# Transformer block: gated cross-attention, self-attention, mixture-of-experts feed-forward

A Trainium2 kernel in raw Bass, and a series of changes to it. Each change is traced through the code, then its result is given.

The kernel handles NB = 4 blocks of L = 256 rows and unrolls everything into one Python list, `order`, of named stages and numbered slots `("a", i)`, which every engine but sync follows, each issuing its own part of a stage. Self-attention works on `q_st` and `k_st`, three-slot stacks: partitions 0 to 63 hold high and low parts of the projections, brought in by `stack` DMAs from `split`, and the partitions from 64 up hold pick rows in `k_st` and the negated row maxima in `q_st`. In slot n the tensor engine computes the scores `("max", n)`, and 12 slots later `("exp", n)`, in which the maximum is already subtracted. The eight PSUM banks are shared through `place`, with `filled` and `emptied` counting fills and releases of each bank. Ordering between engines and DMAs comes from explicit semaphores; `stacked`, `padded` and the `ld_` semaphores count DMAs by 16.

## The inputs

The reference program's inputs, by name, type and shape:

~~~text
x: float32 [4, 256, 128]
ctx_768: float32 [4, 512, 96]
g_xattn: float32 [1]
g_ffn: float32 [1]
L0_xattn_Wq: float32 [128, 128]
L0_xattn_bq: float32 [128]
L0_xattn_Wk: float32 [96, 128]
L0_xattn_bk: float32 [128]
L0_xattn_Wv: float32 [96, 128]
L0_xattn_bv: float32 [128]
L0_ffn_norm1_w: float32 [128]
L0_ffn_norm2_w: float32 [128]
L0_ffn_wq: float32 [128, 128]
L0_ffn_wk: float32 [128, 128]
L0_ffn_wv: float32 [128, 128]
L0_ffn_wo: float32 [128, 128]
L0_ffn_router_w: float32 [128, 8]
L0_ffn_sh_gate: float32 [128, 256]
L0_ffn_sh_up: float32 [128, 256]
L0_ffn_sh_down: float32 [256, 128]
L0_ffn_e_gate: float32 [8, 128, 256]
L0_ffn_e_up: float32 [8, 128, 256]
L0_ffn_e_down: float32 [8, 256, 128]
~~~

## The kernel

This version passes the check below. Parts that the changes do not touch are left out, as marked.

~~~python
from contextlib import ExitStack
import concourse.bass as bass
from concourse import mybir
ALU = mybir.AluOpType
ACT = mybir.ActivationFunctionType
AX_X = mybir.AxisListType.X
F32 = mybir.dt.float32
F32R = mybir.dt.float32r
I32 = mybir.dt.int32
P = 128
LN_EPS = 1e-5
RMS_EPS = 1e-6
LAG = 12
PV_LAG = LAG + 2
NSTACK = 3
M_STEPS = [("mT0", 8, 8), ("mT1", 16, 16)]
C_STEPS = [("uT0", 30, 30), ("uT1", 31, 31), ("cT", 33, 33), ("wo", 35, 35), ("square", 36, 36), ("h2", 37, 37),
           ("h2T", 40, 40), ("router", 42, 42)]
ROUTE_STEPS = [("route_exp1", 42, 42), ("route_top", 44, 44), ("route_exp2", 44, 44), ("route_weights", 45, 45)]
FIRST_STEPS = """f0 g0 xn0 f1 z0 q0 g1 s0 xn1 s1 p0 f2 q1 o0 p1 s2 g2 o1 s3 n0 p2 xn2 h0 o2 k0 p3 t0
                 q2 o3 s4 n1 w0 f3 s5 h1 p4 k1""".split()
MIXED_STEPS = {0: "g3 o4", 1: "p5 xn3", 2: "o5", 3: "q3 n2", 4: "s6", 5: "s7", 6: "h2", 7: "p6 w1", 8: "k2 o6 m0", 9: "p7",
               10: "o7", 11: "n3 m1", 13: "h3", 15: "k3 m2 m3", 18: "m4", 27: "c3", 31: "w2", 42: "m5 m6 m7 m8", 47: "w3"}
BANKS = {"turn": (0, 1, 6), "proj": (2, 3, 7), "sum": (4, 5), "misc": (4, 5)}
EARLY_AT = {47: 1, 62: 1}
EARLY_FROM, EARLY_EVERY = 64, 2
WARM = 11
NEP = 6
NRAW = 2
def bank_uses(kinds, uses):
    place, taken, count = {}, {}, {}
    for n, (kind, use) in enumerate(uses):
        bank = min(kinds[kind], key=lambda i: taken.get(i, i - 8))
        place[use] = (bank, count.get(bank, 0))
        taken[bank], count[bank] = n, count.get(bank, 0) + 1
    return place
def flamingo_block(nc, x_tiles, ctx_T, attn_w, ffn_w, expert_w, out, NB, L):
    D = x_tiles.shape[2]
    KROWS, _, LK = ctx_T.shape
    KD = attn_w.shape[1] - 3 * D - 3
    DC = KD - 1
    NEXP, _, EW = expert_w.shape
    NE = NEXP - 1
    FF = EW // 3
    NT = NB * L // P
    TB = L // P
    KC = LK // P
    DH = 8
    NH = D // DH
    NQ = NH // 4
    SCALE_X = float(D) ** -0.5
    SCALE_H = float(DH) ** -0.5
    NHEADS = NB * NH
    NG = NH // 2
    NSEL = 64 + NH
    groups = [range(0, 2), range(2, NB)]
    def step_of(text):
        return text.rstrip("0123456789"), int(text.lstrip("abcdefghijklmnopqrstuvwxyz"))
    fill_at, read_at = {}, {}
    for b in range(NB):
        steps = M_STEPS + C_STEPS + (ROUTE_STEPS if b % 2 else [])
        for step, fill, read in steps:
            fill_at.setdefault(16 * b + fill, []).append((step, b))
            read_at.setdefault(16 * b + read, []).append((step, b))
    SLOTS_A = max(read_at) + 1
    dense = [(0, 0), (0, 1)] + [(e, b) for b in range(2) for e in range(1, NEXP)]
    dense += [(e, b) for b in range(2, NB) for e in range(NEXP)]
    ND = len(dense)
    last_exp = SLOTS_A
    order = [step_of(text) for text in FIRST_STEPS]
    begun = 0
    tanh_items = []
    def item(n):
        return [("up", n)] + ([("down", n - 1)] if n else [])
    for i in range(SLOTS_A):
        order.append(("a", i))
        order += [step_of(text) for text in MIXED_STEPS.get(i, "").split()]
        if i in EARLY_AT or i >= EARLY_FROM and (i - EARLY_FROM) % EARLY_EVERY == 0:
            order += item(begun)
            if i <= last_exp:
                tanh_items.append(begun)
            begun += 1
# ... lines 83 to 86 left out
    for stage, i in order:
# ... lines 88 to 103 left out
        if stage == "a":
            if i < NHEADS:
                uses.append(("turn", ("max", i)))
            if 0 <= i - LAG < NHEADS:
                uses.append(("proj", ("exp", i - LAG)))
            if 0 <= i - PV_LAG < NHEADS and (i - PV_LAG) % 4 == 3:
                uses.append(("sum", ("pv", (i - PV_LAG) // 4)))
            for step, b in fill_at.get(i, []):
# ... lines 112 to 121 left out
    with ExitStack() as ctx:
        def sb(name, shape, dt=F32):
            return ctx.enter_context(nc.sbuf_tensor(name, shape, dt))
        def sem(name):
            return ctx.enter_context(nc.semaphore(name))
        banks = [ctx.enter_context(nc.psum_tensor(f"bank{i}", [P, 512], F32)) for i in range(8)]
        filled = [sem(f"filled{i}") for i in range(8)]
        emptied = [sem(f"emptied{i}") for i in range(8)]
        ident = sb("ident", [P, P])
        tg = sb("tg", [P, 2])
        attn_s = sb("attn_s", [P, 3 * D + KD + 3])
# ... lines 133 to 159 left out
        ms2 = sb("ms2", [P, NT])
        split = sb("split", [P, 2, 2, 2, L], F32R)
        vh = sb("vh", [P, 2 * TB, NH, 32])
        q_st = sb("q_st", [P, NSTACK, NG, L], F32R)
        k_st = sb("k_st", [P, NSTACK, NH, L], F32R)
        h2hl = split[:].rearrange("p n h q s -> p (n h q s)").rearrange("p (h s) -> p h s", h=2)
        h2hi, h2lo = h2hl[:, 0], h2hl[:, 1]
        mxs = sb("mxs", [P, 2, TB, NSEL])
        ep = sb("ep", [P, NEP, TB, L])
        u = early[:, 2 * NB * LK:2 * NB * LK + NQ * L].rearrange("p (g s) -> p g s", g=NQ)
        rden = sb("rden", [P, TB, NH])
        cn = sb("cn", [P, TB, NH, DH])
        cT = sb("cT", [D, L])
        h2 = sb("h2", [P, TB, D])
        h2T = early[:, 2 * NB * LK + NQ * L:2 * NB * LK + NQ * L + 2 * L].rearrange("p (n s) -> p n s", n=2)
        rt = sb("rt", [P, 12, NT, NE])
# ... lines 176 to 179 left out
        down_s = sb("down_s", [P, 2, NEXP * D])
        whi, wlo = sb("whi", [D, NEXP * 2 * FF], F32R), sb("wlo", [D, NEXP * 2 * FF], F32R)
        warm = whi[:, (NEXP - 1) * 2 * FF:]
        ld_x = [sem(f"ld_x{i}") for i in range(2)]
        ld_ctx = [sem(f"ld_ctx{i}") for i in range(2)]
        ld_attn, ld_ffn = sem("ld_attn"), sem("ld_ffn")
        ld_raw, ld_down = [sem(f"ld_raw{e}") for e in range(NRAW)], [sem(f"ld_down{e}") for e in range(NEXP)]
        out_stored = sem("out_stored")
        pool_step, dve_step = sem("pool_step"), sem("dve_step")
        ident_ready, tg_ready, xb_ready = sem("ident_ready"), sem("tg_ready"), sem("xb_ready")
        router_ready, vh_ready, mxs_ready = sem("router_ready"), sem("vh_ready"), sem("mxs_ready")
        pads_ready, picks_ready = sem("pads_ready"), sem("picks_ready")
        padded = [sem(f"padded{s}") for s in range(NSTACK)]
        stacked = [sem(f"stacked{b}") for b in range(NB)]
        xn_ready, hs_ready, hi_ready = sem("xn_ready"), sem("hs_ready"), sem("hi_ready")
        nb_ready = sem("nb_ready")
        norm1_in, norm1_out, norm2_in, norm2_out, norm3_out = (
            sem("norm1_in"), sem("norm1_out"), sem("norm2_in"), sem("norm2_out"), sem("norm3_out"))
        ms2_ready, h2_ready, h2s_ready, w_split = sem("ms2_ready"), sem("h2_ready"), sem("h2s_ready"), sem("w_split")
        tanh_ready, warm_ready, bqk_ready = sem("tanh_ready"), sem("warm_ready"), sem("bqk_ready")
        route_in, route_exp = sem("route_in"), sem("route_exp")
        def b_of(use):
            return banks[place[use][0]]
        def may_fill(eng, use):
            bank, before = place[use]
            if before:
                eng.wait_ge(emptied[bank], before)
        def full(use):
            return filled[place[use][0]]
        def is_full(eng, use):
            bank, before = place[use]
            eng.wait_ge(filled[bank], before + 1)
        def free(use):
            return emptied[place[use][0]]
        def is_read(eng, use):
            bank, before = place[use]
            eng.wait_ge(emptied[bank], before + 1)
        def k_slot(h):
            return (h % 2) * NG + h // 2
        block = ctx.enter_context(nc.Block())
        def load_expert(sp, e):
            if e >= NRAW:
                sp.wait_ge(w_split, e - NRAW + 1)
            sp.dma_start(raw[:, e % NRAW].rearrange("p k f -> p (k f)"),
                         expert_w[e, :, 0:2 * FF]).then_inc(ld_raw[e % NRAW], 16)
            sp.dma_start(down_s[:, :, e * D:(e + 1) * D],
                         expert_w[e, :, 2 * FF:3 * FF].rearrange("p (f d) -> p f d", f=2)).then_inc(ld_down[e], 16)
        def stack(eng, b, heads):
            s = b % NSTACK
            eng.wait_ge(hi_ready, b + 1)
            is_read(eng, ("qk2", b))
            if b >= NSTACK:
                is_full(eng, ("exp", NH * (b - NSTACK + 1) - 1))
            for p in heads:
                for a in range(2):
                    for c in range(2):
                        r = 32 * p + 16 * a + 8 * c
                        for qk, part, stack in ((0, a, q_st[r:r + 8, s]), (1, c, k_st[r:r + 8, s, p * NG:(p + 1) * NG])):
                            rows = split[64 * p:64 * p + 64, b % 2, part, qk, :].bitcast(F32)
                            eng.dma_start(stack.bitcast(F32), rows).then_inc(stacked[b], 16)
        def copy_pads(sp, s):
            words, maxima = k_st[:].bitcast(F32), q_st[:].bitcast(F32)
            sp.dma_start(words[0:32, s, NG:], words[0:32, 0, NG:]).then_inc(padded[s], 16)
            sp.dma_start(words[32:64, s, :NG], words[32:64, 0, :NG]).then_inc(padded[s], 16)
            sp.dma_start(words[64:NSEL, s], words[64:NSEL, 0]).then_inc(padded[s], 16)
            sp.dma_start(maxima[64:NSEL, s], maxima[64:NSEL, 0]).then_inc(padded[s], 16)
        @block.sync
        def _(sp):
            sp.dma_start(attn_s[:], attn_w).then_inc(ld_attn, 16)
            sp.dma_start(xs[:, 0:4], x_tiles[:, 0:4]).then_inc(ld_x[0], 16)
            sp.dma_start(ctxT[:, 0:1], ctx_T[:, 0:1]).then_inc(ld_ctx[0], 16)
            sp.dma_start(xs[:, 4:8], x_tiles[:, 4:8]).then_inc(ld_x[1], 16)
            sp.dma_start(ctxT[:, 1:4], ctx_T[:, 1:4]).then_inc(ld_ctx[1], 16)
            sp.dma_start(ffn_s[:], ffn_w).then_inc(ld_ffn, 16)
            for e in range(NRAW):
                load_expert(sp, e)
            sp.wait_ge(picks_ready, 2)
            sp.wait_ge(pads_ready, 1)
            for b in range(1, NSTACK):
                copy_pads(sp, b)
            stack(sp, 0, (0, 1))
            for b in range(1, NSTACK):
                stack(sp, b, (0, 1))
            for e in range(NRAW, 5):
                load_expert(sp, e)
            stack(sp, NSTACK, (0, 1))
            for e in range(5, NEXP):
                load_expert(sp, e)
            for b in range(NB):
                is_read(sp, ("down", max(n for n, it in enumerate(dense) if it[1] == b)))
                sp.dma_start(out[:, TB * b:TB * (b + 1)], x1[:, TB * b:TB * (b + 1)]).then_inc(out_stored, 16)
            sp.wait_ge(out_stored, 16 * NB)
        @block.gpsimd
        def _(pool):
            done = [0]
            def step(ins):
                done[0] += 1
                ins.then_inc(pool_step, 1)
                pool.wait_ge(pool_step, done[0])
            step(nc.gpsimd.memset(ident[:], 0.0))
            nc.gpsimd.affine_select(out=ident[:], in_=ident[:], compare_op=ALU.not_equal, fill=1.0, base=0,
                                    pattern=[[-1, P]], channel_multiplier=1).then_inc(ident_ready, 1)
            step(nc.gpsimd.memset(neg_half[:], -0.5))
            nc.gpsimd.memset(router_pad[:], 0.0).then_inc(pool_step, 1)
            for i in range(NE):
                last = nc.gpsimd.memset(widx[:, i:i + 1], float(NE - i))
            last.then_inc(pool_step, 1)
            done[0] += 2
            pool.wait_ge(ident_ready, 1)
            pool.wait_ge(pool_step, done[0])
            def norm1(b):
                ts = slice(b * TB, (b + 1) * TB)
                pool.wait_ge(norm1_in, b + 1)
                nc.gpsimd.tensor_tensor(small[:, 8, ts], small[:, 0, ts], neg_half[:, 0], ALU.pow).then_inc(norm1_out, 1)
            def norm2(b):
                ts = slice(b * TB, (b + 1) * TB)
                pool.wait_ge(norm2_in, b + 1)
                nc.gpsimd.tensor_tensor(small[:, 5:7, ts], small[:, 3:5, ts], neg_half[:], ALU.pow).then_inc(norm2_out, 1)
            def norm3(b):
                ts = slice(b * TB, (b + 1) * TB)
                pool.wait_ge(ms2_ready, TB * (b + 1))
                step(nc.gpsimd.tensor_scalar(small[:, 7, ts], ms2[:, ts], RMS_EPS, None, ALU.add))
                nc.gpsimd.tensor_tensor(small[:, 11, ts], small[:, 7, ts], neg_half[:, 0], ALU.pow).then_inc(norm3_out, 1)
            def clear_pads(s):
                words = k_st[:, s].bitcast(F32)
                step(nc.gpsimd.memset(words[0:32, NG:], 0.0))
                step(nc.gpsimd.memset(words[32:64, :NG], 0.0))
                nc.gpsimd.memset(q_st[64:NSEL, s].bitcast(F32), 0.0).then_inc(pads_ready, 1)
                pool.wait_ge(pads_ready, s + 1)
            def clear_maxima(b):
                is_full(pool, ("exp", NH * (b - NSTACK + 1) - 1))
                pool.wait_ge(w_split, 5)
                nc.gpsimd.memset(q_st[64:NSEL, b % NSTACK].bitcast(F32), 0.0).then_inc(pads_ready, 1)
                pool.wait_ge(pads_ready, b - NSTACK + 2)
            def add_bias(b):
                pool.wait_ge(ld_x[b // 2], 16)
                pool.wait_ge(xn_ready, b + 1)
                xb = xs[:, b * TB:(b + 1) * TB, :]
                nc.gpsimd.tensor_tensor(xb, xb, bv_row.unsqueeze(1).broadcast_to([P, TB, D]),
                                        ALU.add).then_inc(xb_ready, 1)
            def split_weights(e):
                pool.wait_ge(ld_raw[e % NRAW], 16 * (e // NRAW + 1))
                if e == NEXP - 1:
                    is_full(pool, ("fold", 0))
                ws = slice(e * 2 * FF, (e + 1) * 2 * FF)
                words = raw[:, e % NRAW].rearrange("p k f -> p (k f)")
                step(nc.gpsimd.tensor_copy(whi[:, ws], words))
                nc.gpsimd.tensor_tensor(wlo[:, ws], words, whi[:, ws].bitcast(F32), ALU.subtract).then_inc(w_split, 1)
            def split_h2(b):
                is_read(pool, ("h2T", b))
                if b == 0:
                    pool.wait_ge(stacked[2], 256)
                    pool.wait_ge(stacked[3], 256)
                hs = slice(b * L, (b + 1) * L)
                step(nc.gpsimd.tensor_copy(h2hi[:, hs], h2T[:, b % 2, :]))
                nc.gpsimd.tensor_tensor(h2lo[:, hs], h2T[:, b % 2, :], h2hi[:, hs].bitcast(F32),
                                        ALU.subtract).then_inc(h2s_ready, 1)
            def tables():
                nc.gpsimd.memset(mxs[:], 0.0).then_inc(mxs_ready, 1)
                step(nc.gpsimd.memset(vh[:], 0.0))
                nc.gpsimd.memset(vh[:, :, :, DH:DH + 1], 1.0).then_inc(vh_ready, 1)
                pool.wait_ge(ld_ffn, 16)
                nc.gpsimd.tensor_copy(router_pad[:, 0:NE], router_s).then_inc(router_ready, 1)
            for stage, i in order:
                if stage == "f":
                    norm1(i)
                elif stage == "g":
                    if i == 0:
                        pool.wait_ge(ld_attn, 16)
                        pool.wait_ge(tg_ready, 1)
                        step(nc.gpsimd.tensor_scalar(bv_row, bv_row, tg[:, 0:1], None, ALU.mult))
                    add_bias(i)
                elif stage == "o" and i % TB == TB - 1:
                    norm2(i // TB)
                elif stage == "z":
                    pool.wait_ge(norm1_out, 2)
                    pool.wait_ge(xb_ready, 1)
                    clear_pads(i)
                elif stage == "t":
                    tables()
                elif stage == "m":
                    split_weights(i)
                elif stage == "c":
                    clear_maxima(i)
                elif stage == "a":
                    for kind, b in read_at.get(i, []):
                        if kind == "square":
                            norm3(b)
                        if kind == "h2T":
                            split_h2(b)
        @block.scalar
        def _(act):
            act.wait_ge(ld_attn, 16)
            nc.scalar.activation(tg[:], gates, ACT.Tanh).then_inc(tg_ready, 1)
            is_full(act, ("fold", 0))
            nc.scalar.copy(bqk_s[:], b_of(("fold", 0))[0:KD, P:P + 1]).then_inc(bqk_ready, 1)
            nc.scalar.copy(Wqk_s[:], b_of(("fold", 0))[:, 0:KD]).then_inc(free(("fold", 0)), 1)
            def copy_picks(s):
                picks = ident[64:NSEL, 64:64 + NH].rearrange("r (g p) -> r p g", p=2)
                for p in range(2):
                    nc.scalar.copy(k_st[64:NSEL, s, p * NG:(p + 1) * NG, :],
                                   picks[:, p].unsqueeze(2).broadcast_to([NH, NG, L])).then_inc(picks_ready, 1)
            act.wait_ge(ident_ready, 1)
            copy_picks(0)
            def v_out(b):
                is_full(act, ("v", b))
                nc.scalar.copy(vx[:, b * KC:(b + 1) * KC, :].rearrange("p c d -> p (c d)"),
                               b_of(("v", b))[:]).then_inc(free(("v", b)), 1)
            def x_exp(i):
                act.wait_ge(nb_ready, i + 1)
                if i >= 2:
                    is_full(act, ("pT", i - 2))
                nc.scalar.activation(probs[:, i % 2, :], b_of(("s", i))[:], ACT.Exp, bias=small[:, 1, i:i + 1],
                                     scale=SCALE_X, accum_out=small[:, 2, i:i + 1]).then_inc(free(("s", i)), 1)
            def x_turned(i):
                is_full(act, ("pT", i))
                if i >= 2:
                    is_full(act, ("o", i - 2))
                nc.scalar.copy(probsT[:, i % 2].rearrange("p c t -> p (c t)"),
                               b_of(("pT", i))[:]).then_inc(free(("pT", i)), 1)
            def h_turned(b):
                is_full(act, ("hT", b))
                if b == 0:
                    act.wait_ge(ld_ffn, 16)
                nc.scalar.activation(xnT[:, b, :], b_of(("hT", b))[:, 0:L], ACT.Copy, scale=n1_s).then_inc(free(("hT", b)), 1)
            def qk_split(b):
                is_full(act, ("qk2", b))
                if b >= 2:
                    act.wait_ge(stacked[b - 2], 256)
                nc.scalar.copy(split[:, b % 2, 0].rearrange("p q s -> p (q s)"),
                               b_of(("qk2", b))[:]).then_inc(hi_ready, 1)
            def v_split(b):
                is_full(act, ("v2", b))
                if b == 0:
                    act.wait_ge(vh_ready, 1)
                if b >= 2:
                    is_full(act, ("pv", NQ * (b - 1) - 1))
                nc.scalar.copy(vh[:, b % 2 * TB:(b % 2 + 1) * TB, :, 0:DH],
                               b_of(("v2", b))[:, 0:TB * D].rearrange("p (t h d) -> p t h d", t=TB, h=NH)
                               ).then_inc(free(("v2", b)), 1)
            def misc(step, b):
                if step in ("mT0", "mT1"):
                    half = int(step[2])
                    use = ("mT", b, half)
                    is_full(act, use)
                    if b == 0 and half == 0:
                        for i in range(1, NSTACK):
                            act.wait_ge(padded[i], 64)
                    rows = b_of(use)[64:NSEL, 0:L].unsqueeze(1).broadcast_to([NH, NG // 2, L])
                    nc.scalar.mul(q_st[64:NSEL, b % NSTACK, 4 * half:4 * half + 4, :], rows, -1.0).then_inc(free(use), 1)
                if step == "cT":
                    is_full(act, ("cT", b))
                    nc.scalar.copy(cT[:], b_of(("cT", b))[:, 0:L]).then_inc(free(("cT", b)), 1)
                if step == "square":
                    is_read(act, ("wo", b))
                    if b >= 1:
                        is_full(act, ("h2T", b - 1))
                    for j in range(TB):
                        i = b * TB + j
                        last = nc.scalar.activation(h2[:, j, :], y[:, i, :], ACT.Square, scale=float(D) ** -0.5,
                                                    accum_out=ms2[:, i:i + 1])
                        last.then_inc(ms2_ready, 1)
# ... lines 442 to 455 left out
            def a_slot(slot):
                n = slot - LAG
                if 0 <= n < NHEADS:
                    is_full(act, ("exp", n))
                    if n >= NEP:
# ... lines 461 to 463 left out
                n = slot - PV_LAG - 1
                if 0 <= n < NHEADS and n % 4 == 3:
                    g = n // 4
                    is_full(act, ("pv", g))
# ... lines 468 to 473 left out
            def dense_up(n):
                is_full(act, ("gate", n))
                if n >= 2:
                    is_read(act, ("up", n - 2))
                if n in tanh_items:
                    nc.scalar.activation(silu[:, n % 2], b_of(("gate", n))[:], ACT.Tanh, scale=0.5).then_inc(tanh_ready, 1)
                else:
                    nc.scalar.activation(silu[:, n % 2], b_of(("gate", n))[:],
                                         ACT.Silu).then_inc(free(("gate", n)), 1)
            for stage, i in order:
                if stage == "q":
                    v_out(i)
                elif stage == "s":
                    x_exp(i)
                elif stage == "p":
                    x_turned(i)
                elif stage == "h":
                    h_turned(i)
                elif stage == "k":
                    qk_split(i)
                elif stage == "w":
                    v_split(i)
                elif stage == "a":
                    a_slot(i)
                elif stage == "up":
                    dense_up(i)
        @block.vector
        def _(dve):
            done = [0]
            def step(ins):
                done[0] += 1
                ins.then_inc(dve_step, 1)
                dve.wait_ge(dve_step, done[0])
            def norm_stats(k, b, src):
                for i in range(b * TB, (b + 1) * TB):
                    last = nc.vector.bn_stats(bn6[:, k, i, :], src[:, i, :])
                    last.then_inc(dve_step, 1)
                done[0] += TB
                dve.wait_ge(dve_step, done[0])
                for i in range(b * TB, (b + 1) * TB):
                    last = nc.vector.bn_aggr(mv[:, k, i, :], bn6[:, k, i, :])
                    last.then_inc(dve_step, 1)
                done[0] += TB
                dve.wait_ge(dve_step, done[0])
            def first_stats(b):
                dve.wait_ge(ld_x[b // 2], 16)
                norm_stats(0, b, xs)
                ts = slice(b * TB, (b + 1) * TB)
                nc.vector.tensor_scalar(small[:, 0, ts], mv[:, 0, ts, 1], LN_EPS, None, ALU.add).then_inc(norm1_in, 1)
            def first_norm(b):
                dve.wait_ge(norm1_out, b + 1)
                for i in range(b * TB, (b + 1) * TB):
                    last = nc.vector.tensor_scalar(y[:, i, :], xs[:, i, :], mv[:, 0, i, 0:1], small[:, 8, i:i + 1],
                                                   ALU.subtract, ALU.mult)
                last.then_inc(xn_ready, 1)
            def xn_turn(b):
                is_full(dve, ("xnT", b))
                nc.vector.tensor_copy(xnT[:, b, :], b_of(("xnT", b))[:, 0:L]).then_inc(free(("xnT", b)), 1)
            def q_bias(b):
                if b == 0:
                    dve.wait_ge(bqk_ready, 1)
                is_full(dve, ("q", b))
                nc.vector.tensor_scalar(qT[0:KD, b, :], b_of(("q", b))[0:KD, 0:L], bqk_s[:], None,
                                        ALU.add).then_inc(free(("q", b)), 1)
            def second_stats(b):
                ts = slice(b * TB, (b + 1) * TB)
                norm_stats(1, b, x1)
                step(nc.vector.tensor_scalar(small[:, 3, ts], mv[:, 1, ts, 1], LN_EPS, None, ALU.add))
                step(nc.vector.reciprocal(small[:, 0, ts], small[:, 3, ts]))
                step(nc.vector.tensor_tensor(small[:, 4, ts], mv[:, 1, ts, 1], small[:, 0, ts], ALU.mult))
                nc.vector.tensor_scalar(small[:, 4, ts], small[:, 4, ts], RMS_EPS, None, ALU.add).then_inc(norm2_in, 1)
            def second_norm(b):
                dve.wait_ge(norm2_out, b + 1)
                for i in range(b * TB, (b + 1) * TB):
                    last = nc.vector.tensor_scalar(y[:, i, :], x1[:, i, :], mv[:, 1, i, 0:1], small[:, 5, i:i + 1],
                                                   ALU.subtract, ALU.mult)
                    last.then_inc(dve_step, 1)
                done[0] += TB
                dve.wait_ge(dve_step, done[0])
                for i in range(b * TB, (b + 1) * TB):
                    last = nc.vector.tensor_scalar(xs[:, i, :], y[:, i, :], small[:, 6, i:i + 1], None, ALU.mult)
                last.then_inc(hs_ready, 1)
            def x_max(i):
                is_full(dve, ("s", i))
                step(nc.vector.reduce_max(small[:, 7, i:i + 1], b_of(("s", i))[:], AX_X))
                nc.vector.tensor_scalar(small[:, 1, i:i + 1], small[:, 7, i:i + 1], -SCALE_X, None,
                                        ALU.mult).then_inc(nb_ready, 1)
            def x_out(i):
# ... lines 562 to 565 left out
                step(nc.vector.tensor_scalar(small[:, 10, i:i + 1], small[:, 9, i:i + 1], tg[:, 0:1], None, ALU.mult))
                dve.wait_ge(xb_ready, i // TB + 1)
                is_full(dve, ("o", i))
                nc.vector.scalar_tensor_tensor(out=x1[:, i, :], in0=b_of(("o", i))[:, 0:D],
# ... lines 570 to 575 left out
            def qk_rest(b):
                dve.wait_ge(hi_ready, b + 1)
                is_full(dve, ("qk2", b))
                nc.vector.tensor_tensor(split[:, b % 2, 1].rearrange("p q s -> p (q s)"), b_of(("qk2", b))[:],
                                        split[:, b % 2, 0].rearrange("p q s -> p (q s)").bitcast(F32),
                                        ALU.subtract).then_inc(free(("qk2", b)), 1)
# ... lines 582 to 585 left out
                def spread(col):
                    return rs[:, col, ts].unsqueeze(2).broadcast_to(wide)
# ... lines 588 to 682 left out
            def dense_down(n):
                e, b = dense[n]
                is_full(dve, ("down", n))
                for j in range(TB):
                    i = TB * b + j
                    c = tg[:, 1:2] if e == 0 else cw[:, i, e - 1:e]
                    last = nc.vector.scalar_tensor_tensor(out=x1[:, i, :], in0=b_of(("down", n))[:, j * D:(j + 1) * D],
                                                          scalar=c, in1=x1[:, i, :], op0=ALU.mult, op1=ALU.add)
                last.then_inc(free(("down", n)), 1)
                is_read(dve, ("down", n))
# ... lines 693 to 717 left out
        def _(pe):
            def written(use):
                is_read(pe, use)
            def xn_turn(b):
                pe.wait_ge(xn_ready, b + 1)
                may_fill(pe, ("xnT", b))
                for j in range(TB):
                    last = pe.transpose(b_of(("xnT", b))[:, j * P:(j + 1) * P], y[:, b * TB + j, :], ident[:])
                last.then_inc(full(("xnT", b)), 1)
# ... lines 727 to 739 left out
            def x_scores(i):
                b = i // TB
                if i % TB == 0:
                    written(("q", b))
                may_fill(pe, ("s", i))
                pe.matmul(b_of(("s", i))[:], qT[0:KD, b, (i % TB) * P:(i % TB + 1) * P], ctxT[0:KD, b, :],
                          start=True, stop=True).then_inc(full(("s", i)), 1)
            def x_turn(i):
                written(("s", i))
                may_fill(pe, ("pT", i))
                for c in range(KC):
                    last = pe.transpose(b_of(("pT", i))[:, c * P:(c + 1) * P], probs[:, i % 2, c * P:(c + 1) * P], ident[:])
                last.then_inc(full(("pT", i)), 1)
            def x_out(i):
                written(("pT", i))
                written(("v", i // TB))
                may_fill(pe, ("o", i))
                for c in range(KC):
                    last = pe.matmul(b_of(("o", i))[:, 0:D], probsT[:, i % 2, c, :], vx[:, (i // TB) * KC + c, :],
                                     start=(c == 0), stop=(c == KC - 1))
                last.then_inc(full(("o", i)), 1)
            def h_turn(b):
                pe.wait_ge(hs_ready, b + 1)
                may_fill(pe, ("hT", b))
                for j in range(TB):
                    last = pe.transpose(b_of(("hT", b))[:, j * P:(j + 1) * P], xs[:, b * TB + j, :], ident[:])
                last.then_inc(full(("hT", b)), 1)
            def qk_proj(b):
                written(("hT", b))
                if b == 0:
                    pe.wait_ge(ld_ffn, 16)
                may_fill(pe, ("qk2", b))
                for i in range(2):
                    last = pe.matmul(b_of(("qk2", b))[:, i * L:(i + 1) * L], wqk[:, i, :], xnT[:, b, :],
                                     start=True, stop=True)
                last.then_inc(full(("qk2", b)), 1)
            def v2_proj(b):
                written(("hT", b))
                may_fill(pe, ("v2", b))
                for j in range(TB):
                    last = pe.matmul(b_of(("v2", b))[:, j * D:(j + 1) * D], xnT[:, b, j * P:(j + 1) * P], wv_s,
                                     start=True, stop=True)
                last.then_inc(full(("v2", b)), 1)
            def misc(step, b):
                if step in ("mT0", "mT1"):
                    half = int(step[2])
                    use = ("mT", b, half)
                    is_read(pe, ("max", NH * b + 8 * half + 7))
                    may_fill(pe, use)
                    for j in range(TB):
                        last = pe.transpose(b_of(use)[0:NSEL, j * P:(j + 1) * P], mxs[:, half, j, :], ident[:])
                    last.then_inc(full(use), 1)
                if step in ("uT0", "uT1"):
                    j = int(step[2])
                    is_read(pe, ("pv", NQ * (b + 1) - 1))
                    may_fill(pe, ("uT", b, j))
                    for g in range(NQ):
                        last = pe.transpose(b_of(("uT", b, j))[:, g * P:(g + 1) * P], u[:, g, j * P:(j + 1) * P],
                                            ident[:])
                    last.then_inc(full(("uT", b, j)), 1)
                if step == "cT":
# ... lines 801 to 803 left out
                    for j in range(TB):
                        last = pe.transpose(b_of(("cT", b))[:, j * P:(j + 1) * P], cn[:, j].rearrange("p h d -> p (h d)"),
                                            ident[:])
                    last.then_inc(full(("cT", b)), 1)
                if step == "wo":
# ... lines 809 to 814 left out
                if step == "h2T":
                    pe.wait_ge(h2_ready, b + 1)
                    may_fill(pe, ("h2T", b))
                    for j in range(TB):
                        last = pe.transpose(b_of(("h2T", b))[:, j * P:(j + 1) * P], h2[:, j, :], ident[:])
                    last.then_inc(full(("h2T", b)), 1)
                if step == "router":
                    is_read(pe, ("h2T", b))
                    if b == 0:
                        pe.wait_ge(router_ready, 1)
                    may_fill(pe, ("router", b))
                    for j in range(TB):
                        last = pe.matmul(b_of(("router", b))[:, j * P:(j + 1) * P], h2T[:, b % 2, j * P:(j + 1) * P],
                                         router_pad[:], start=True, stop=True)
                    last.then_inc(full(("router", b)), 1)
            def a_slot(slot):
                n = slot
                if n < NHEADS:
                    b, h = n // NH, n % NH
                    if n == 0:
                        pe.wait_ge(picks_ready, 2)
                    if h == 0:
                        if 1 <= b < NSTACK:
                            pe.wait_ge(padded[b], 64)
                        else:
                            pe.wait_ge(pads_ready, b // NSTACK + 1)
                        pe.wait_ge(stacked[b], 256)
                    may_fill(pe, ("max", n))
                    for j in range(TB):
                        last = pe.matmul(b_of(("max", n))[:, j * L:(j + 1) * L],
                                         q_st[0:NSEL, b % NSTACK, h // 2, j * P:(j + 1) * P],
                                         k_st[0:NSEL, b % NSTACK, k_slot(h), :], start=True, stop=True)
                    last.then_inc(full(("max", n)), 1)
                n = slot - LAG
                if 0 <= n < NHEADS:
                    b, h = n // NH, n % NH
                    if h % 8 == 0:
                        written(("mT", b, h // 8))
                    may_fill(pe, ("exp", n))
                    for j in range(TB):
                        last = pe.matmul(b_of(("exp", n))[:, j * L:(j + 1) * L],
                                         k_st[0:NSEL, b % NSTACK, k_slot(h), j * P:(j + 1) * P],
                                         q_st[0:NSEL, b % NSTACK, h // 2, :], start=True, stop=True)
                    last.then_inc(full(("exp", n)), 1)
                n = slot - PV_LAG
                if 0 <= n < NHEADS and n % 4 == 3:
                    b, g = n // NH, n // 4
                    is_read(pe, ("exp", n - 1))
                    is_read(pe, ("exp", n))
                    written(("v2", b))
                    may_fill(pe, ("pv", g))
                    for j in range(TB):
                        for m in range(4 * g, 4 * g + 4):
                            r = 32 * (m % 4)
                            last = pe.matmul(b_of(("pv", g))[r:r + 32, 0:L], vh[:, b % 2 * TB + j, m % NH, :],
                                             ep[:, m % NEP, j, :], start=(j == 0), stop=(j == TB - 1),
                                             tile_position=(0, r))
# ... lines 872 to 874 left out
            def dense_up(n):
# ... lines 876 to 878 left out
                hs = slice(b * L, (b + 1) * L)
                for i, use in ((0, ("gate", n)), (1, ("up", n))):
                    may_fill(pe, use)
                    for k in range(2):
                        bank = b_of(use)[:, k * L:(k + 1) * L]
                        fs = slice(((2 * e + i) * 2 + k) * P, ((2 * e + i) * 2 + k + 1) * P)
                        pe.matmul(bank, whi[:, fs], h2hi[:, hs], start=True, stop=False)
                        pe.matmul(bank, whi[:, fs], h2lo[:, hs], start=False, stop=False)
                        last = pe.matmul(bank, wlo[:, fs], h2hi[:, hs], start=False, stop=True)
                    last.then_inc(full(use), 1)
            def dense_down(n):
                e, b = dense[n]
                is_read(pe, ("up", n))
                pe.wait_ge(ld_down[e], 16)
                may_fill(pe, ("down", n))
                for j in range(TB):
                    for f in range(2):
                        last = pe.matmul(b_of(("down", n))[:, j * D:(j + 1) * D],
                                         act_t[:, n % 2, f * L + j * P:f * L + (j + 1) * P],
                                         down_s[:, f, e * D:(e + 1) * D], start=(f == 0), stop=(f == 1))
                last.then_inc(full(("down", n)), 1)
# ... lines 900 to 930 left out
def kernel(**inputs):
# ... lines 932 to 937 left out
    NB, L, D = x.shape
    NE = get["ffn_router_w"].shape[1]
    f32 = x.dtype
    def rows(a):
        return np.broadcast_to(a.reshape(1, -1), (D, a.size))
    def whole(a):
        return np.concatenate([a, np.zeros((D - a.shape[0], a.shape[1]), f32)])
    def by_parity(w):
        return w.reshape(D, 8, 2, 8).transpose(0, 2, 3, 1).reshape(D, D)
# ... lines 947 to 951 left out
    def expert(gate, up, down):
        return np.concatenate([gate, up, down.reshape(2, D, D).transpose(1, 0, 2).reshape(D, 2 * D)], 1)
# ... lines 954 to 965 left out
    args = [nc.dram_tensor(k, a.shape, _mybir.dt.from_np(a.dtype), kind="ExternalInput").ap() for k, a in arrays.items()]
    out = nc.dram_tensor("out_0_dram", arrays["x_tiles"].shape, _mybir.dt.from_np(f32), kind="ExternalOutput").ap()
# ... lines 968 to 971 left out
~~~

## The check

Each version is built for the chip and then run in the instruction-level simulator with its race detector on. The run must end, and the outputs must be finite and agree with the reference within bounds. A version can fail by a data race (a PSUM bank conflict among them), a semaphore race, a deadlock, NaN or inf, wrong values, a read of memory that it has not written, or a refusal by the build. The simulator fills memory that was never written with NaN and refuses most reads of bytes that still belong to an earlier tile.

## Change 1, to the kernel above

~~~diff
--- before.py
+++ after.py
@@ -18,9 +18,9 @@
            ("h2T", 40, 40), ("router", 42, 42)]
 ROUTE_STEPS = [("route_exp1", 42, 42), ("route_top", 44, 44), ("route_exp2", 44, 44), ("route_weights", 45, 45)]
 FIRST_STEPS = """f0 g0 xn0 f1 z0 q0 g1 s0 xn1 s1 p0 f2 q1 o0 p1 s2 g2 o1 s3 n0 p2 xn2 h0 o2 k0 p3 t0
-                 q2 o3 s4 n1 w0 f3 s5 h1 p4 k1""".split()
-MIXED_STEPS = {0: "g3 o4", 1: "p5 xn3", 2: "o5", 3: "q3 n2", 4: "s6", 5: "s7", 6: "h2", 7: "p6 w1", 8: "k2 o6 m0", 9: "p7",
-               10: "o7", 11: "n3 m1", 13: "h3", 15: "k3 m2 m3", 18: "m4", 27: "c3", 31: "w2", 42: "m5 m6 m7 m8", 47: "w3"}
+                 q2 o3 s4 n1 w0 f3 s5 h1""".split()
+MIXED_STEPS = {0: "p4", 1: "k1 g3", 2: "o4", 3: "p5 xn3", 4: "o5", 5: "q3 n2", 6: "s6", 7: "h2 s7", 8: "p6 w1", 9: "k2 o6 m0", 10: "p7",
+               11: "o7", 12: "n3 m1", 14: "h3", 15: "m2 m3", 17: "k3", 18: "m4", 27: "c3", 31: "w2", 42: "m5 m6 m7 m8", 47: "w3"}
 BANKS = {"turn": (0, 1, 6), "proj": (2, 3, 7), "sum": (4, 5), "misc": (4, 5)}
 EARLY_AT = {47: 1, 62: 1}
 EARLY_FROM, EARLY_EVERY = 64, 2
~~~

The change moves `p4`, `k1` and most stages of `MIXED_STEPS` to later slots and puts `k3` in slot 17, after `m2` and `m3`. Two things are to be checked: whether `probs` and `probsT` halves are each consumed before `x_exp` and `x_turned` rewrite them, and whether every wait on `hi_ready` and `stacked` can be met in the order each engine now follows.

`x_exp(i)` rewrites `probs[:, i % 2, :]` behind `is_full(act, ("pT", i - 2))`. The last transpose of `x_turn(i - 2)`, the reader of that half, raises that count, and the page "TensorE: Matmul & The Clock Gate" of the Trainium skill has matmuls complete in program order. `x_turned(i)` waits for `("o", i - 2)` in the same manner. In the new lists `p4` (slot 0) and `p5` (slot 3) precede `s6` and `s7` (slots 6, 7), and `o4` (2) and `o5` (4) precede `p6` (8) and `p7` (10). Each half is consumed first.

`hi_ready` rises at `k0`, then in slots 1, 9 and 17. `stack(sp, 0, (0, 1))` needs only the value 1 and stands ahead of block 1's call, so the slot 0 wait on `stacked[0]` does not need `k1`. Blocks 1 and 2 need 2 and 3, and their matmuls start in slots 16 and 32. The loads for `m2` and `m3` stand behind block 2's call and ahead of block 3's, so they need `k2`, not `k3`. `qk_split(3)` waits for `stacked[1]`, whose copies need slot 1. Block 3's copies need slots 17 and 27, and slot 48 is the first to read them. Each of these waits points backwards.

Verdict: it passes the check.

Result: the version passed the check.

## Change 2, on top of change 1

~~~diff
--- before.py
+++ after.py
@@ -52,7 +52,7 @@
     SCALE_H = float(DH) ** -0.5
     NHEADS = NB * NH
     NG = NH // 2
-    NSEL = 64 + NH
+    NSEL = 96
     groups = [range(0, 2), range(2, NB)]
     def step_of(text):
         return text.rstrip("0123456789"), int(text.lstrip("abcdefghijklmnopqrstuvwxyz"))
@@ -66,7 +66,7 @@
     dense = [(0, 0), (0, 1)] + [(e, b) for b in range(2) for e in range(1, NEXP)]
     dense += [(e, b) for b in range(2, NB) for e in range(NEXP)]
     ND = len(dense)
-    last_exp = SLOTS_A
+    last_exp = NHEADS - 1 + LAG
     order = [step_of(text) for text in FIRST_STEPS]
     begun = 0
     tanh_items = []
@@ -253,11 +253,11 @@
             sp.dma_start(ffn_s[:], ffn_w).then_inc(ld_ffn, 16)
             for e in range(NRAW):
                 load_expert(sp, e)
+            stack(sp, 0, (0,))
             sp.wait_ge(picks_ready, 2)
             sp.wait_ge(pads_ready, 1)
             for b in range(1, NSTACK):
                 copy_pads(sp, b)
-            stack(sp, 0, (0, 1))
             for b in range(1, NSTACK):
                 stack(sp, b, (0, 1))
             for e in range(NRAW, 5):
@@ -378,7 +378,7 @@
                 picks = ident[64:NSEL, 64:64 + NH].rearrange("r (g p) -> r p g", p=2)
                 for p in range(2):
                     nc.scalar.copy(k_st[64:NSEL, s, p * NG:(p + 1) * NG, :],
-                                   picks[:, p].unsqueeze(2).broadcast_to([NH, NG, L])).then_inc(picks_ready, 1)
+                                   picks[:, p].unsqueeze(2).broadcast_to([32, NG, L])).then_inc(picks_ready, 1)
             act.wait_ge(ident_ready, 1)
             copy_picks(0)
             def v_out(b):
@@ -425,7 +425,7 @@
                     if b == 0 and half == 0:
                         for i in range(1, NSTACK):
                             act.wait_ge(padded[i], 64)
-                    rows = b_of(use)[64:NSEL, 0:L].unsqueeze(1).broadcast_to([NH, NG // 2, L])
+                    rows = b_of(use)[64:NSEL, 0:L].unsqueeze(1).broadcast_to([32, NG // 2, L])
                     nc.scalar.mul(q_st[64:NSEL, b % NSTACK, 4 * half:4 * half + 4, :], rows, -1.0).then_inc(free(use), 1)
                 if step == "cT":
                     is_full(act, ("cT", b))
@@ -491,6 +491,8 @@
                     h_turned(i)
                 elif stage == "k":
                     qk_split(i)
+                    if i == 0:
+                        stack(act, 0, (1,))
                 elif stage == "w":
                     v_split(i)
                 elif stage == "a":
~~~

The change sets `NSEL` to 96, shortens `last_exp`, and divides the stacking of block 0 between the sync and scalar queues. Two things are to be checked: whether partitions 80 to 95 of `k_st` and `q_st` are written and add nothing to the scores, and whether the two `stack` calls together bring `stacked[0]` to 256 exactly when all rows have landed.

`picks` is now `ident[64:96, 64:80]`. Its rows 80 to 95 lie off the diagonal and hold 0.0, and `copy_picks(0)` writes all 32 partitions of `k_st` with them, `[32, NG, L]` being `NSEL - 64` wide. `clear_pads(0)` sets `q_st[64:NSEL, 0]` to zero, and `copy_pads` carries `64:NSEL` of both tensors to slots 1 and 2. For the exp pass `mT` transposes all 96 columns of `mxs`, which `tables()` clears whole, into bank rows 0 to 95, and the scalar engine writes rows 64 to 95 on. Partitions 80 to 95 are written before use, and the zeros in `k_st` make their products zero.

`stack(sp, 0, (0,))` makes 8 copies for partitions 0 to 31, and `stack(act, 0, (1,))` makes 8 for partitions 32 to 63. Each brings 128, together exactly 256, so 256 requires every increment of every copy. The rows are disjoint from each other and from the pads `[0:32, NG:]` and `[32:64, :NG]`, so the sync call may precede the `pads_ready` wait. The scalar call needs `qk_rest(0)`, which needs only `hi_ready` at 1 and a full bank. `qk_split(2)` still waits for 256 before it rewrites `split[:, 0]`.

Verdict: it passes the check.

Result: the version passed the check.

## Change 3, on top of change 2

~~~diff
--- before.py
+++ after.py
@@ -19,7 +19,7 @@
 ROUTE_STEPS = [("route_exp1", 42, 42), ("route_top", 44, 44), ("route_exp2", 44, 44), ("route_weights", 45, 45)]
 FIRST_STEPS = """f0 g0 xn0 f1 z0 q0 g1 s0 xn1 s1 p0 f2 q1 o0 p1 s2 g2 o1 s3 n0 p2 xn2 h0 o2 k0 p3 t0
                  q2 o3 s4 n1 w0 f3 s5 h1""".split()
-MIXED_STEPS = {0: "p4", 1: "k1 g3", 2: "o4", 3: "p5 xn3", 4: "o5", 5: "q3 n2", 6: "s6", 7: "h2 s7", 8: "p6 w1", 9: "k2 o6 m0", 10: "p7",
+MIXED_STEPS = {0: "p4", 1: "k1 g3", 2: "z1 o4", 3: "p5 xn3", 4: "o5", 5: "q3 n2", 6: "s6", 7: "h2 s7", 8: "p6 w1", 9: "k2 o6 z2 m0", 10: "p7",
                11: "o7", 12: "n3 m1", 14: "h3", 15: "m2 m3", 17: "k3", 18: "m4", 27: "c3", 31: "w2", 42: "m5 m6 m7 m8", 47: "w3"}
 BANKS = {"turn": (0, 1, 6), "proj": (2, 3, 7), "sum": (4, 5), "misc": (4, 5)}
 EARLY_AT = {47: 1, 62: 1}
@@ -189,7 +189,6 @@
         ident_ready, tg_ready, xb_ready = sem("ident_ready"), sem("tg_ready"), sem("xb_ready")
         router_ready, vh_ready, mxs_ready = sem("router_ready"), sem("vh_ready"), sem("mxs_ready")
         pads_ready, picks_ready = sem("pads_ready"), sem("picks_ready")
-        padded = [sem(f"padded{s}") for s in range(NSTACK)]
         stacked = [sem(f"stacked{b}") for b in range(NB)]
         xn_ready, hs_ready, hi_ready = sem("xn_ready"), sem("hs_ready"), sem("hi_ready")
         nb_ready = sem("nb_ready")
@@ -237,12 +236,6 @@
                         for qk, part, stack in ((0, a, q_st[r:r + 8, s]), (1, c, k_st[r:r + 8, s, p * NG:(p + 1) * NG])):
                             rows = split[64 * p:64 * p + 64, b % 2, part, qk, :].bitcast(F32)
                             eng.dma_start(stack.bitcast(F32), rows).then_inc(stacked[b], 16)
-        def copy_pads(sp, s):
-            words, maxima = k_st[:].bitcast(F32), q_st[:].bitcast(F32)
-            sp.dma_start(words[0:32, s, NG:], words[0:32, 0, NG:]).then_inc(padded[s], 16)
-            sp.dma_start(words[32:64, s, :NG], words[32:64, 0, :NG]).then_inc(padded[s], 16)
-            sp.dma_start(words[64:NSEL, s], words[64:NSEL, 0]).then_inc(padded[s], 16)
-            sp.dma_start(maxima[64:NSEL, s], maxima[64:NSEL, 0]).then_inc(padded[s], 16)
         @block.sync
         def _(sp):
             sp.dma_start(attn_s[:], attn_w).then_inc(ld_attn, 16)
@@ -254,10 +247,6 @@
             for e in range(NRAW):
                 load_expert(sp, e)
             stack(sp, 0, (0,))
-            sp.wait_ge(picks_ready, 2)
-            sp.wait_ge(pads_ready, 1)
-            for b in range(1, NSTACK):
-                copy_pads(sp, b)
             for b in range(1, NSTACK):
                 stack(sp, b, (0, 1))
             for e in range(NRAW, 5):
@@ -304,13 +293,18 @@
                 words = k_st[:, s].bitcast(F32)
                 step(nc.gpsimd.memset(words[0:32, NG:], 0.0))
                 step(nc.gpsimd.memset(words[32:64, :NG], 0.0))
+                picks = ident[64:NSEL, 64:64 + NH].rearrange("r (g p) -> r p g", p=2)
+                for p in range(2):
+                    if s > 0:
+                        step(nc.gpsimd.tensor_copy(k_st[64:NSEL, s, p * NG:(p + 1) * NG, :],
+                                                   picks[:, p].unsqueeze(2).broadcast_to([32, NG, L])))
                 nc.gpsimd.memset(q_st[64:NSEL, s].bitcast(F32), 0.0).then_inc(pads_ready, 1)
                 pool.wait_ge(pads_ready, s + 1)
             def clear_maxima(b):
                 is_full(pool, ("exp", NH * (b - NSTACK + 1) - 1))
                 pool.wait_ge(w_split, 5)
                 nc.gpsimd.memset(q_st[64:NSEL, b % NSTACK].bitcast(F32), 0.0).then_inc(pads_ready, 1)
-                pool.wait_ge(pads_ready, b - NSTACK + 2)
+                pool.wait_ge(pads_ready, b + 1)
             def add_bias(b):
                 pool.wait_ge(ld_x[b // 2], 16)
                 pool.wait_ge(xn_ready, b + 1)
@@ -352,8 +346,11 @@
                 elif stage == "o" and i % TB == TB - 1:
                     norm2(i // TB)
                 elif stage == "z":
-                    pool.wait_ge(norm1_out, 2)
-                    pool.wait_ge(xb_ready, 1)
+                    if i > 0:
+                        pool.wait_ge(norm1_out, 3)
+                        pool.wait_ge(xb_ready, 3)
+                        pool.wait_ge(norm2_out, 1)
+                        pool.wait_ge(router_ready, 1)
                     clear_pads(i)
                 elif stage == "t":
                     tables()
@@ -422,9 +419,6 @@
                     half = int(step[2])
                     use = ("mT", b, half)
                     is_full(act, use)
-                    if b == 0 and half == 0:
-                        for i in range(1, NSTACK):
-                            act.wait_ge(padded[i], 64)
                     rows = b_of(use)[64:NSEL, 0:L].unsqueeze(1).broadcast_to([32, NG // 2, L])
                     nc.scalar.mul(q_st[64:NSEL, b % NSTACK, 4 * half:4 * half + 4, :], rows, -1.0).then_inc(free(use), 1)
                 if step == "cT":
@@ -836,10 +830,7 @@
                     if n == 0:
                         pe.wait_ge(picks_ready, 2)
                     if h == 0:
-                        if 1 <= b < NSTACK:
-                            pe.wait_ge(padded[b], 64)
-                        else:
-                            pe.wait_ge(pads_ready, b // NSTACK + 1)
+                        pe.wait_ge(pads_ready, b + 1)
                         pe.wait_ge(stacked[b], 256)
                     may_fill(pe, ("max", n))
                     for j in range(TB):
~~~

The change removes `copy_pads` and `padded`, and has Pool fill the pads of slots 1 and 2 in new stages `z1` and `z2`. Two things are to be checked: whether `pads_ready` at `b + 1` means that the slot of block `b` is prepared, and whether `clear_pads` writes every pad row of `k_st` and `q_st` in its slot without overlapping another engine's access.

Pool raises `pads_ready` once in each of `z0`, `z1` (slot 2), `z2` (slot 9) and `c3` (slot 27), in that order, and waits for the new value each time. The counts 1, 2, 3 and 4 stand for blocks 0 to 3. The tensor engine asks for `b + 1` in slots 0, 16, 32 and 48, and `c3` itself needs only `("exp", 15)`, filled in slot 27, and `w_split` at 5, reached by `m4` in slot 18. The waits ahead of `z1` count Pool's own earlier work: `f0` to `f2`, `g0` to `g2`, `o1` and `t0`. So `b + 1` means a prepared slot, and it is reached in time.

`clear_pads(s)` writes `words[0:32, NG:]`, `words[32:64, :NG]`, for `s > 0` both halves of the pick rows on partitions 64 to 95, and `q_st[64:NSEL, s]`. Each step is waited for, and the last memset raises the count. For slot 0 the scalar engine writes the picks, and slot 0 waits for `picks_ready` at 2. `stack` writes `[0:32]` of heads `:NG` and `[32:64]` of heads `NG:` in `k_st` and `[0:64]` in `q_st`, all disjoint from these. The scalar engine's `mT` writes follow matmuls that waited for `pads_ready`, and with `copy_pads` gone no DMA reads slot 0's pads.

Verdict: it passes the check.

Result: the version passed the check.

## Change 4, on top of change 2

~~~diff
--- before.py
+++ after.py
@@ -422,9 +422,6 @@
                     half = int(step[2])
                     use = ("mT", b, half)
                     is_full(act, use)
-                    if b == 0 and half == 0:
-                        for i in range(1, NSTACK):
-                            act.wait_ge(padded[i], 64)
                     rows = b_of(use)[64:NSEL, 0:L].unsqueeze(1).broadcast_to([32, NG // 2, L])
                     nc.scalar.mul(q_st[64:NSEL, b % NSTACK, 4 * half:4 * half + 4, :], rows, -1.0).then_inc(free(use), 1)
                 if step == "cT":
@@ -836,10 +833,7 @@
                     if n == 0:
                         pe.wait_ge(picks_ready, 2)
                     if h == 0:
-                        if 1 <= b < NSTACK:
-                            pe.wait_ge(padded[b], 64)
-                        else:
-                            pe.wait_ge(pads_ready, b // NSTACK + 1)
+                        pe.wait_ge(pads_ready, b + 1)
                         pe.wait_ge(stacked[b], 256)
                     may_fill(pe, ("max", n))
                     for j in range(TB):
~~~

The change drops the scalar engine's `padded` wait and has the tensor engine wait for `pads_ready` at `b + 1` for every block. Two things are to be checked: whether `pads_ready` can reach `b + 1` before the work that depends on that wait, and whether the copies of `copy_pads` are ordered against the accesses to `k_st` and `q_st` they touch.

Pool raises `pads_ready` in two places: `z0` brings it to 1 and `c3` to 2. Block 1 now asks for 2 in slot 16. `c3` waits for `("exp", 15)`, which the tensor engine fills in slot 27, behind its own wait in slot 16. That is a closed circle, and block 2 would ask for 3, a value that no line produces. This fault is met in slot 16.

The fourth copy of each `copy_pads` call reads `q_st[64:NSEL, 0]` and counts on `padded[1]` or `padded[2]`. In slot 8 the scalar engine's `mT0` step for block 0 writes `q_st[64:NSEL, 0, 0:4]`. It waits for the `("mT", 0, 0)` bank, and the matmuls behind that bank waited for `picks_ready`, `pads_ready` and `stacked[0]`. `stacked[0]` counts the `p = 0` copies, issued ahead of `copy_pads`, and the scalar engine's own copies. With the loop over `act.wait_ge(padded[i], 64)` deleted, nothing on the way to the write counts `padded`.

The write to `q_st` is unordered with the DMA reads of the same partitions, and a late copy would carry block 0's maxima into another slot's pads. Slot 8 comes ahead of slot 16, so this conflict is met first.

Verdict: it fails with a data race.

Result: the version failed with a data race.

~~~text
RaceCondition: Single-core race (core 0)
WRITE(q_st) without proper synchronization with prior op READ(q_st) that updates padded2 to 64, but this WRITE only waited on padded2 >= 0. The prior op is SDMA packets on HWDGE queue of SP (qSPDynamicHW) engines 0,1,2,3,4,5,6,7,8,9,10,11,12,13,14,15 (#25 on engine 0).
Prior Instruction I-81 :  SP DMACopy out=[dt.float32@q_st_set+397312:[[6144, 32], [1, 2048]]] in=[dt.float32@q_st_set+393216:[[6144, 32], [1, 2048]]] queue=qSPDynamicHW mode=Copy oob_is_err=True cce_op=AluOpType.bypass single_packet=False ant_dge_precooked=False  update:S[padded2]+=16
Current Instruction I-389 : ACT Activation wait:S[filled4]>=5 out=[dt.float32r@q_st_set+393216:[[6144, 32], [1, 1024]]] in=[dt.float32@bank4_set+32768:[[512, 32], [0, 4], [1, 256]], 0, -1, 0] func=ActivationFunctionType.Identity  update:S[emptied4]++1
~~~

## Change 5, on top of change 2

~~~diff
--- before.py
+++ after.py
@@ -352,8 +352,11 @@
                 elif stage == "o" and i % TB == TB - 1:
                     norm2(i // TB)
                 elif stage == "z":
-                    pool.wait_ge(norm1_out, 2)
-                    pool.wait_ge(xb_ready, 1)
+                    if i > 0:
+                        pool.wait_ge(norm1_out, 3)
+                        pool.wait_ge(xb_ready, 3)
+                        pool.wait_ge(norm2_out, 1)
+                        pool.wait_ge(router_ready, 1)
                     clear_pads(i)
                 elif stage == "t":
                     tables()
~~~

The change makes stage `z` wait only for `i > 0`, with a longer list of semaphores, so `clear_pads(0)` starts without the `norm1_out` and `xb_ready` waits. Two things are to be checked: whether `clear_pads(0)` shares no bytes with `norm1` or `add_bias` instructions still running, and whether later readers of those two results have waits of their own.

`order` holds one `z` stage, `z0`, so the branch under `i > 0` never runs and `clear_pads(0)` follows `norm1(1)` directly. Its memsets write `k_st[0:32]` of heads `NG:`, `k_st[32:64]` of heads `:NG` and `q_st[64:NSEL, 0]`, and both tensors come from `sb` calls of their own. `norm1` reads `small[:, 0, ts]` and `neg_half` and writes `small[:, 8, ts]`; `add_bias` reads `bv_row` and adds into `xs`. No byte is shared. The first two memsets keep their `step` waits, and the third still brings `pads_ready` to 1.

The result of `norm1(b)` is read by `first_norm(b)` on the vector engine behind `dve.wait_ge(norm1_out, b + 1)`. `second_stats`, which rewrites `small[:, 0, ts]`, runs on that same engine after this wait. The result of `add_bias(b)` is taken by `x_out`, which has `dve.wait_ge(xb_ready, i // TB + 1)`. On Pool, `norm2` and `norm3` work on other rows of `small`, the next `add_bias` on another block of `xs`, and `bv_row` was finished under `step`. Every reader has a wait of its own.

Verdict: it passes the check.

Result: the version passed the check.
